# A change to a kernel

A Trainium2 kernel in Tile for eight cores. Each change is traced through the code before it is run; then its result is given, and at the end why.

## The inputs

From the reference program:

~~~python
kernel_name = 'mk_flamingo_gated_d2_seqx_r8_b66513'
~~~

The reference program's inputs, by name, type and shape, before any split over the cores:

~~~text
x: bfloat16 [4, 256, 512]
ctx_4096: bfloat16 [4, 64, 512]
g_xattn: bfloat16 [2]
g_ffn: bfloat16 [2]
L0_xattn_Wq: bfloat16 [512, 4096]
L0_xattn_bq: bfloat16 [4096]
L0_xattn_Wkv: bfloat16 [512, 2048]
L0_xattn_bkv: bfloat16 [2048]
L0_xattn_Wo: bfloat16 [4096, 512]
L0_xattn_bo: bfloat16 [512]
L0_ffn_w_gate_up: bfloat16 [2752, 512]
L0_ffn_w_down: bfloat16 [512, 1376]
L1_xattn_Wq: bfloat16 [512, 4096]
L1_xattn_Wk: bfloat16 [512, 1024]
L1_xattn_Wv: bfloat16 [512, 1024]
L1_xattn_Wo: bfloat16 [4096, 512]
L1_xattn_q_norm_w: bfloat16 [128]
L1_xattn_k_norm_w: bfloat16 [128]
L1_ffn_base_W: bfloat16 [512, 512]
L1_ffn_gate_W: bfloat16 [28, 512]
L1_ffn_lora_A: bfloat16 [28, 8, 512]
L1_ffn_lora_B: bfloat16 [28, 512, 8]
~~~

## The kernel

This version passes the check below. Parts that the changes do not touch are left out, as marked.

~~~python
import math
from contextlib import ExitStack
from concourse import bass, mybir
from concourse.libnrt import (
    PhysicalAddress,
    get_dma_mask_from_physical,
    logical_to_physical_core_id,
)
from concourse.masks import make_identity
F32 = mybir.dt.float32
BF = mybir.dt.bfloat16
AF = mybir.ActivationFunctionType
OP = mybir.AluOpType
AX = mybir.AxisListType
PAIRS = ("core_a", "core_b")
# ... lines 16 to 53 stand in the diff
        "x": (PAIRS, None, None),
        "ctx_4096": (PAIRS, None, None),
        "L0_xattn_Wq": (None, "hbm"),
        "L0_xattn_bq": ("hbm",),
        "L0_xattn_Wo": ("hbm", None),
        "L1_xattn_Wq": (None, "hbm"),
        "L1_xattn_Wk": (None, "hbm"),
        "L1_xattn_Wv": (None, "hbm"),
        "L1_xattn_Wo": ("hbm", None),
    }
def _target(arm, rank):
    chip = arm.logical - arm.logical % 8
    dst = logical_to_physical_core_id(
        (chip + rank) % 128, arm.node_id_4, trn_type="TRN2"
    )
    mask = get_dma_mask_from_physical(arm.pa.phys, dst)
    return PhysicalAddress.from_phys(dst), mask
def kernel(tc, ins, outs):
    nc = tc.nc
    out = outs[0][:]
    ins = {k: v[:] for k, v in ins.items()}
    pid = nc.partition_id()
    par = pid % 2
    POOL = mybir.EngineType.Pool
    ET = mybir.EngineType
    with ExitStack() as es:
        cp = es.enter_context(tc.tile_pool(name="const", bufs=1))
        wp = es.enter_context(tc.tile_pool(name="wts", bufs=1))
        ap = es.enter_context(tc.tile_pool(name="acts", bufs=1))
        tp = es.enter_context(tc.tile_pool(name="tmp", bufs=3))
        pa = es.enter_context(
            tc.tile_pool(name="pa", bufs=1, space=bass.MemoryType.PSUM)
        )
        ps2 = es.enter_context(tc.tile_pool(name="ps2", bufs=1, space=bass.MemoryType.PSUM))
        es.enter_context(tc.manual_schedule(engines={ET.PE, ET.Activation, ET.DVE, ET.Pool, ET.SP}))
# ... lines 89 to 92 left out
        def bank(which, shape, dt=F32):
            if which >= 4:
                return pair(which - 4, 512 if dt is F32 else 1024, dt)[:, 0, 0:shape[1]]
            return pa.tile(shape, dt, tag=f"b{which}", name=f"ps_b{which}")
        def pst(n=1024, which=None, dt=BF):
            if which is None:
                which = turn["t"]
                turn["t"] ^= 1
            return bank(which + 2, [128, n], dt)
        def acc(which=None):
            if which is None:
                which = turn["a"]
                turn["a"] ^= 1
            return bank(which, [128, 512])
        def copy(eng, dst, src):
            return eng.copy(dst, src) if eng is act else eng.tensor_copy(dst, src)
# ... lines 109 to 163 left out
        gwT = wp.tile([128, 4, 28], BF, name="gwT")
# ... lines 165 to 168 left out
        ident = cp.tile([128, 128], BF, name="ident")
        make_identity(nc, ident[:])
# ... lines 171 to 191 left out
        recv_b = ap.tile([128, 512], BF, name="recv_b")
        recv_f = [ap.tile([128, 8, 256], BF, name=f"recv_f{j}") for j in range(2)]
        for j in range(2):
            pool.memset(recv_f[j][:], 0.0)
        vz = ap.tile([128, 2, 512], BF, name="vz")
        pool.memset(vz[:], 0.0)
        wk1 = wp.tile([128, 4, 512], BF, tag="wC", name="wk1")
        wv1 = wp.tile([128, 4, 512], BF, tag="wD", name="wv1")
        wq1 = wp.tile([128, 4, 2048], BF, tag="wB", name="wq1")
        wo1 = wp.tile([128, 16, 512], BF, tag="wA", name="wo1")
        lbn = wp.tile([112, 128, 8], BF, name="lbn")
        lbp = wp.tile([112, 8, 128], BF, name="lbp")
        lb = wp.tile([112, 2, 512], BF, name="lb")
        def transpose4(dst, src, eng=dve):
            p = pst(512)
            for k in range(4):
                pe.transpose(p[:, k * 128:(k + 1) * 128], src[:, k * 128:(k + 1) * 128], ident[:])
            copy(eng, dst, p[:].rearrange("p (k t) -> p k t", k=4))
        ctxT = ap.tile([128, 4, 64], BF, name="ctxT")
        xT = ap.tile([128, 4, 2, 128], BF, tag="xv", name="xT")
        bT = cp.tile([128, 32], F32, name="bT")
        te = cp.tile([128, 4], F32, name="te")
        tg = cp.tile([128, 4], F32, name="tg")
        xb = ap.tile([128, 512], F32, name="xb")
        kT0 = ap.tile([128, 4, 64], BF, name="kT0")
        vT0 = ap.tile([128, 4, 64], BF, name="vT0")
        qT0 = ap.tile([128, 16, 2, 128], BF, tag="q", name="qT0")
        vw = ap.tile([128, 8, 512], BF, tag="vo", name="vw")
# ... lines 220 to 226 stand in the diff
            shared_outs=[recv_a[:], xs[1][:], recv_b[:], recv_f[0][:], recv_f[1][:], wgA[:], wuA[:], wdA[:], wbA[:]],
            sems=10,
        ) as cc:
            def send_partner(dst, src, slot):
                for arm in tc.SwitchCoreId([POOL]):
                    pa_, mask = _target(arm, (arm.logical % 8) ^ 1)
                    cc.remote_dma(dst, src, remote_sem=cc.sems[slot], pid=pa_.pnc, routing_id=pa_.rid, dma_engine_mask=mask)
            def recv(dst, slot):
                cc.wait_inc(cc.sems[slot], 16, acquire=[dst])
            D = {}
            def small(key, w, bufs=3):
                D[key] = t = tp.tile([128, w], F32, tag=key.rstrip("0123456789"), name=key, bufs=bufs)
                return t
            def ss(eng, o, i, a, b=None, op0=OP.mult, op1=OP.add):
                eng.tensor_scalar(o, i, a, b, op0, *(() if b is None else (op1,)))
            def t4(key, b, src, n=128):
                D[key] = p = bank(b, [128, 4 * n], BF)
                for k in range(4):
                    pe.transpose(p[:, k * n:(k + 1) * n], src[0:n, k * 128:(k + 1) * 128], ident[0:n, 0:n])
            wz = ap.tile([128, 512], BF, name="wz")
            dve.memset(wz[:], 0.0)
            D["warm"] = pair(1)[:, 0, :]
            def warm(m):
                for _ in range(m):
                    pe.matmul(D["warm"][:], wz[:, 0:128], wz[:], start=True, stop=True)
            warm(8)
            xr = {0: x_own, 1: x_oth}
            def ln_steps(pre, src):
                def b_(w):
                    D[pre, "st", w] = t = tp.tile([128, 6], F32, tag="bst", name="st")
                    dve.bn_stats(t[:], src(w)[:])
                def a_(w):
                    D[pre, "mv", w] = t = tp.tile([128, 2], F32, tag="bmv", name="mv")
                    dve.bn_aggr(t[:], D[pre, "st", w][:])
                def l_(w):
                    D[pre, "rs", w] = t = tp.tile([128, 1], F32, tag="brs", name="rs")
                    act.activation(t[:], D[pre, "mv", w][:, 1:2], AF.Ln, bias=eps5[:])
                def e_(w):
                    r = D[pre, "rs", w][:]
                    act.activation(r, r, AF.Exp, scale=-0.5)
                def x_(w):
                    D[pre, "xl", w] = t = tp.tile([128, 512], BF, tag="h", name="xl")
                    dve.tensor_scalar(t[:], src(w)[:], D[pre, "mv", w][:, 0:1], D[pre, "rs", w][:], OP.subtract, OP.mult)
                return b_, a_, l_, e_, x_
            lnz, lny = ln_steps("z", lambda w: xr[w]), ln_steps("y", lambda w: x2)
# ... lines 272 to 281 left out
            def ZT(e, b, w):
                if w == 2:
                    t4(("zt", w), b, ctx, 64)
                    warm(3)
                else:
                    t4(("zt", w), b, D["z", "xl", w])
            def ZC(e, b, w):
                copy(e, ctxT[:] if w == 2 else xT[:, :, w, :], D["zt", w][:].rearrange("p (k t) -> p k t", k=4))
            def ZR(e, b):
                D["zr"] = p = bank(b, [128, 1024], BF)
                pe.transpose(p[:, 0:32], rows[:], ident[0:32, 0:32])
            def ZRE(e, b):
                dve.tensor_copy(bT[:], D["zr"][:, 0:32])
            def ZTA(e, b):
                act.activation(te[:], gates[:], AF.Exp, scale=-2.0)
            def ZTD(e, b):
                dve.tensor_scalar(te[:], te[:], 1e30, 1.0, OP.min, OP.add)
                dve.reciprocal(te[:], te[:])
                dve.tensor_scalar(tg[:], te[:], 2.0, -1.0, OP.mult, OP.add)
            def ZXA(e, b):
                pool.tensor_scalar(xb[:], bo[:], tg[:, 0:1], None, OP.mult)
            def ZXB(e, b):
                pool.tensor_tensor(xb[:], xb[:], x_own[:], OP.add)
            def ZK(e, b, i):
                D["zk", i] = p = bank(b, [128, 512])
# ... lines 307 to 311 left out
            def ZKE(e, b, i):
                bcol = 16 + 4 * i
                dve.tensor_tensor(
                    (kT0, vT0)[i][:], D["zk", i][:, 0:256].rearrange("p (h t) -> p h t", h=4),
                    bT[:, bcol:bcol + 4].unsqueeze(2).broadcast_to([128, 4, 64]), OP.add)
            def ZQ(e, b, t):
                D["zq", t] = p = bank(b, [128, 512])
# ... lines 319 to 323 left out
            def ZQE(e, b, t):
                for j in range(2):
                    h = 2 * t + j
                    src = D["zq", t][:, j * 256:(j + 1) * 256].rearrange("p (b t) -> p b t", b=2)
                    if e is act:
                        act.activation(qT0[:, h, :, :], src, AF.Identity, bias=bT[:, h:h + 1])
                    else:
                        ss(dve, qT0[:, h, :, :], src, bT[:, h:h + 1], op0=OP.add)
            def ZS(e, b, i):
                D["zs", i] = p = bank(b, [128, 512])
# ... lines 334 to 338 left out
            def ZM(e, b, i):
                dve.tensor_reduce(small(f"zmx{i}", 8, 4)[:], z3(i), AX.X, OP.max)
            def ZU(e, b, i):
                D["zu", i] = t = tp.tile([128, 8, 64], F32, tag="f", name="sb0")
                dve.tensor_tensor(t[:], z3(i), D[f"zmx{i}"][:].unsqueeze(2).broadcast_to([128, 8, 64]), OP.subtract)
            def ZP(e, b, i):
                D["ze", i] = t = tp.tile([128, 8, 64], BF, tag="qsq", name="e0", bufs=5)
                act.activation(t[:], D["zu", i][:], AF.Exp, scale=ISQ)
            def ZSM(e, b, i):
                dve.tensor_reduce(small(f"zsm{i}", 8, 4)[:], D["ze", i][:], AX.X, OP.add)
            def ZRC(e, b, i):
                dve.reciprocal(small(f"zrc{i}", 8, 4)[:], D[f"zsm{i}"][:])
            def ZN(e, b, i):
                D["zp", i] = t = tp.tile([128, 8, 64], BF, tag="pn0", name="pn0", bufs=4)
                e.tensor_tensor(t[:], D["ze", i][:], D[f"zrc{i}"][:].unsqueeze(2).broadcast_to([128, 8, 64]), OP.mult)
            def ZNT(e, b, i):
                t4(("zn", i), b, D["zp", i][:].rearrange("p h t -> p (h t)"))
            def ZNE(e, b, i):
                copy(e, pT0[:, i // 2, i % 2 * 4:i % 2 * 4 + 4, :], D["zn", i][:].rearrange("p (k t) -> p k t", k=4))
            def ZW(e, b, j):
                D["zw", j] = p = bank(b, [128, 512])
                for i in range(2):
                    pe.matmul(p[i * 64:(i + 1) * 64, :], vT0[:, j // 2, :], wo0[:, 2 * j + i, :], start=True, stop=True)
            def ZWE(e, b, j):
                copy(e, vw[:, j, :], D["zw", j][:])
            def ZO(e, b, i):
                blk, j = divmod(i, 10)
                if j == 0:
                    D["zo", blk] = bank(b, [128, 512])
# ... lines 368 to 372 left out
            def ZSC(e, b):
                copy(e, snd_a[:], D["zo", 1][:])
            def ZSD(e, b):
                send_partner(recv_a[:], snd_a[:], 0)
            def ZRV(e, b):
                recv(recv_a[:], 0)
            def ZRI(e, b):
                pe.matmul(D["zo", 0][:], ident[:], recv_a[:], start=False, stop=True)
            def last64(q, i):
                return slice((2 * q + i) * 172 + 108, (2 * q + i) * 172 + 172)
            def FT(e, b, w):
                D["ft", w] = p = bank(b, [128, 1024], BF)
                if w == 2:
                    for r in range(8):
                        pe.transpose(p[:, r * 64:(r + 1) * 64], wdn[:, r * 172:r * 172 + 128], ident[0:64, 0:64])
                    for q in range(4):
                        for i in range(2):
                            pe.transpose(p[i * 64:(i + 1) * 64, 512 + q * 64:576 + q * 64], wdn[:, last64(q, i)], ident[0:64, 0:64])
                    return
                for x, m in ((0, 128), (1, 44)):
                    for k in range(4):
                        o = k * 172 + x * 128
                        pe.transpose(p[:, o:o + m], (wg, wu)[w][0:m, x, k * 128:(k + 1) * 128], ident[0:m, 0:m])
            def FE(e, b, w):
                p = D["ft", w]
                if w == 2:
                    copy(e, wdS[:, 0:8, :].rearrange("p c d -> p (c d)"), p[:, 0:512])
                    ss(dve, wdS[:, 8:12, :].rearrange("p c d -> p (c d)"), p[:, 512:768], fresh[:])
                else:
                    copy(e, (wgS, wuS)[w][:].rearrange("p k j -> p (k j)"), p[:, 0:688])
            sent = ((wgA, wgS, 4), (wuA, wuS, 5), (wdA, wdS, 6), (wbA, wbS, 9))
            def FS(e, b, w):
                dst, src, slot = sent[w]
                cc.remote_dma_broadcast_einops(dst[:], src[:].rearrange("p a b -> p (a b)"), remote_sem=cc.sems[slot],
                                               repeat="R p f -> S p R f")
            def FR(e, b, w):
                recv(sent[w][0][:], sent[w][2])
# ... lines 410 to 416 stand in the diff
                    for k in range(4):
                        pe.transpose(p[:, o + k * m:o + (k + 1) * m], src[:, k * 128:(k + 1) * 128], ident[0:m, 0:m])
            def WE(e, b):
                p = D["wt"]
                copy(e, wbS[:, :, 0:64], p[:, 0:256].rearrange("p (k n) -> p k n", k=4))
                copy(e, wbS[:, :, 64:92], p[:, 256:368].rearrange("p (k n) -> p k n", k=4))
                copy(e, gwT[:].rearrange("p k n -> p (k n)"), p[:, 368:480])
            def load_after(last, out, in_):
                w_ = ld(out=out, in_=in_)
                tc.add_manual_dep(w_.ins, last.ins.name,
                                  mybir.DependencyInfo(mybir.DependencyClass.Sync, mybir.DependencyReason.DATA),
                                  reason="transfers between cores go first")
            def load_kv1(last, w, m):
                for k in range(4):
                    load_after(last, w[:, k, :], kin(ins[m])[:, k, :])
            def load_l1(last):
                for q in range(4):
                    load_after(last, lbn[q * 28:(q + 1) * 28, :, :], ins["L1_ffn_lora_B"][:, q * 128:(q + 1) * 128, :])
                wq1_d = kin(ins["L1_xattn_Wq"])
                for c in range(4):
                    for k in range(4):
                        ld(out=wq1[:, k, c * 512:(c + 1) * 512], in_=wq1_d[:, k, c * 512:(c + 1) * 512])
                wo1_d = kin(ins["L1_xattn_Wo"])
                for c in range(16):
                    ld(out=wo1[:, c, :], in_=wo1_d[:, c, :])
            def LB(e, b):
                pool.tensor_copy(lbp[:], lbn[:].rearrange("e o r -> e r o"))
                for i in range(2):
                    for q in range(4):
                        ld(out=lb[:, i, q * 128:(q + 1) * 128], in_=lbp[q * 28 + i * 14:q * 28 + i * 14 + 14, :, :])
            def X2(e, b):
                load_l1(dve.scalar_tensor_tensor(x2[:], D["zo", 0][:], tg[:, 0:1], xb[:], OP.mult, OP.add))
            def YB(e, b):
                lny[0](0)
            def YA(e, b):
                lny[1](0)
            def YL(e, b):
# ... lines 454 to 478 stand in the diff
                g_mm(i, wgA, p[:, 0, :])
            def GU(e, b, i):
                g_mm(i, wuA, D["g", i][:, 1, :])
            def GS(e, b, i):
                D["sg", i] = sg = tp.tile([128, 512], F32, tag="f", name="sg")
                act.activation(sg[:], D["g", i][:, 0, :], AF.Silu)
            def GM(e, b, i):
                dve.tensor_tensor(hT[:, i * 4:i * 4 + 4, :].rearrange("p c t -> p (c t)"), D["sg", i][:], D["g", i][:, 1, :], OP.mult)
            def YD(e, b, c):
                if c == 0:
                    D["py"] = bank(b, [128, 512])
                pe.matmul(D["py"][:], hT[:, c, :], wdA[:].rearrange("p r (c d) -> p r c d", c=12)[:, :, c, :], start=c == 0, stop=c == 11)
            x3T, recv_x = [t[:, 0:256].bitcast(BF).rearrange("p (k t) -> p k t", k=4) for t in xs]
            ns = [t[:, 256:260] for t in xs]
            srcs = {0: x3T, 1: recv_x, 2: ctxT}
            x3b = ap.tile([128, 512], F32, name="x3b")
            wqk = cp.tile([128, 1], F32, name="wqk")
            b2s = cp.tile([128, 2], F32, name="b2s")
            kT1 = ap.tile([128, 4, 384], BF, tag="pk", name="kT1")
            v1 = ap.tile([128, 2, 512], BF, tag="xv", name="v1")
            qT1 = ap.tile([128, 2, 16, 128], BF, tag="q", name="qT1")
            rq = ap.tile([128, 2, 16], F32, name="rq")
            oT1 = ap.tile([128, 2, 16, 128], BF, tag="vo", name="oT1")
            snd_b = ap.tile([128, 512], BF, tag="snd", name="snd_b")
            units = [(blk, g, jj) for blk in (1, 0) for g in range(4) for jj in range(2)]
            n = len(units)
            def X3(e, b):
# ... lines 506 to 514 stand in the diff
            def LV(e, b):
                act.activation(small("lv3", 1)[:], D["sv3"][:], AF.Ln, bias=eps5[:], scale=1.0 / 512)
            def NS0(e, b):
                act.activation(ns[0][:, 0:1], D["lv3"][:], AF.Exp, scale=-0.5)
            def NS1(e, b):
                act.activation(ns[0][:, 1:2], D["lv3"][:], AF.Exp, bias=l128[:], scale=-1.0)
            def NS2(e, b):
                ss(dve, ns[0][:, 2:3], D["lv3"][:], -0.5)
            def NS3(e, b):
                ss(dve, ns[0][:, 3:4], D["lv3"][:], -0.5, lisq[:])
            def BB(e, b):
                D["b2"] = p = bank(b, [128, 1024], BF)
                pe.transpose(p[:, 0:32], rows2[:], ident[0:32, 0:32])
# ... lines 528 to 539 stand in the diff
                recv(xs[1][:], 1)
            def kv(w, which, b, weight):
                if w == 2:
                    p = bank(b, [128, 512])
                    D["k", w], D["v", w] = p[0:64, :], p[64:128, :]
                    for k in range(4):
                        for wt, o in ((wk1, "k"), (wv1, "v")):
                            pe.matmul(D[o, w], ctxT[:, k, :], wt[:, k, :], start=k == 0, stop=k == 3)
                    return
                if w == 1:
                    D[which, w] = bank(b, [128, 512])[:]
                elif which == "k":
                    p = pair(b)
                    D["k", w], D["v", w] = p[:, 0, :], p[:, 1, :]
                for k in range(4):
                    pe.matmul(D[which, w], srcs[w][:, k, :], weight[:, k, :], start=k == 0, stop=k == 3)
            def PK(e, b, w):
                kv(w, "k", b, wk1)
            def PV(e, b, w):
                kv(w, "v", b, wv1)
            def rows_of(w):
                return 64 if w == 2 else 128
            def KSQ(e, b, w):
                D["ksq", w] = t = tp.tile([128, 512], F32, tag="f", name="ksq")
                act.activation(t[0:rows_of(w), :], D["k", w], AF.Square)
            def VC(e, b, w):
                pv = D["v", w]
                if w == 2:
                    act.copy(vz[0:64, 0, :], pv)
                    act.copy(vz[64:128, 1, :], pv)
                else:
                    act.activation(v1[:, w, :], pv, AF.Copy, scale=ns[w][:, 0:1])
            def KSS(e, b, w):
                m = rows_of(w)
                dve.tensor_reduce(small(f"kss{w}", 4)[0:m, :], D["ksq", w][0:m, :].rearrange("p (h d) -> p h d", h=4), AX.X, OP.add)
            def RKL(e, b, w):
                m = rows_of(w)
                act.activation(small(f"rk{w}", 4)[0:m, :], D[f"kss{w}"][0:m, :], AF.Ln, bias=eps6[0:m, :], scale=1.0 / 128 if w == 2 else ns[w][:, 1:2])
            def RKE(e, b, w):
                r = D[f"rk{w}"][0:rows_of(w), :]
                act.activation(r, r, AF.Exp, scale=-0.5, **({} if w == 2 else {"bias": ns[w][:, 2:3]}))
            def KN(e, b, w):
                D["kn", w] = kn = tp.tile([128, 512], BF, tag="h", name="kn")
                m = rows_of(w)
                dve.tensor_tensor(kn[0:m, :].rearrange("p (h d) -> p h d", h=4), D["k", w].rearrange("p (h d) -> p h d", h=4),
                                  D[f"rk{w}"][0:m, :].unsqueeze(2).broadcast_to([m, 4, 128]), OP.mult)
            def KT(e, b, w):
                t4(("kt", w), b, D["kn", w], rows_of(w))
            def KE(e, b, w):
                p3 = D["kt", w][:].rearrange("p (h t) -> p h t", h=4)
                if w == 2:
                    ss(dve, kT1[:, :, 0:64], p3, wqk[:])
                    ss(dve, kT1[:, :, 320:384], p3, wqk[:])
                else:
                    ss(dve, kT1[:, :, 64 + w * 128:192 + w * 128], p3, wqk[:])
# ... lines 595 to 601 left out
            def QA(e, b, i):
                D["q", i] = bank(b, [128, 512])
                q_mm(i, 0)
            def QB(e, b, i):
# ... lines 606 to 608 left out
            def QE(e, b, i):
                copy(e, q_dst(i), D["q", i][:])
            def QS(e, b, i):
                D["qs", i] = sq = tp.tile([128, 512], BF, tag="qsq", name="qsq", bufs=5)
                if e is act:
                    act.activation(sq[:], D["q", i][:], AF.Square)
                else:
                    pool.tensor_tensor(sq[:], q_dst(i), q_dst(i), OP.mult)
# ... lines 617 to 619 left out
            def RM(e, b, i):
                blk, g0, g1 = rq_groups(i)
                D["rm", i] = p = bank(b, [128, 512])
# ... lines 623 to 626 left out
            def RL(e, b, i):
                blk, g0, g1 = rq_groups(i)
                act.activation(rq[:, blk, g0 * 4:g1 * 4], D["rm", i][:, 0:(g1 - g0) * 4], AF.Ln, bias=eps6[:], scale=ns[blk][:, 1:2])
            def RE(e, b, i):
                blk, g0, g1 = rq_groups(i)
                r = rq[:, blk, g0 * 4:g1 * 4]
                act.activation(r, r, AF.Exp, bias=ns[blk][:, 3:4], scale=-0.5)
            def A(e, b, u):
# ... lines 635 to 639 left out
            def M(e, b, u):
                dve.tensor_reduce(small(f"m2{u}", 2, 4)[:], D["s", u][:, :, 0:320], AX.X, OP.max)
# ... lines 642 to 644 left out
            def NB(e, b, u):
                dve.scalar_tensor_tensor(small(f"nb{u}", 2, 4)[:], D[f"m2{u}"][:], -1.0, rq_u(u), OP.mult, OP.mult)
            def E(e, b, u):
                D["pr", u] = pr = tp.tile([128, 2, 320], BF, tag="pr", name="pr", bufs=5)
                sm = small(f"sm{u}", 2, 5)
                for i in range(2):
                    act.activation(pr[:, i, :], D["s", u][:, i, 0:320], AF.Exp, bias=D[f"nb{u}"][:, i:i + 1],
                                   scale=rq_u(u)[:, i:i + 1], accum_out=sm[:, i:i + 1])
            def RC(e, b, u):
                dve.reciprocal(small(f"rc{u}", 2, 5)[:], D[f"sm{u}"][:])
            def N0(e, b, u, i=0):
                pr = D["pr", u]
                ss(e, pr[:, i, :], pr[:, i, :], D[f"rc{u}"][:, i:i + 1])
            def N1(e, b, u):
                N0(e, b, u, 1)
            def B(e, b, u):
                pr = D["pr", u][:].rearrange("p i k -> p (i k)")
                D["t", u] = p = bank(b, [128, 640], BF)
                for dcol, scol in ((0, 0), (128, 384), (256, 128), (384, 512), (512, 256)):
                    pe.transpose(p[:, dcol:dcol + 128], pr[:, scol:scol + 128], ident[:])
            def PT(e, b, u):
                D["pt", u] = pT = tp.tile([128, 640], BF, tag="pT", name="pT", bufs=4)
                dve.tensor_copy(pT[:], D["t", u][:])
            def C(e, b, u):
                blk, g, jj = units[u]
                if b is not None:
                    D["po", blk, g] = bank(b, [128, 512])
                o = D["po", blk, g][:, jj * 256:(jj + 1) * 256]
                pT, gs = D["pt", u], slice(g * 128, (g + 1) * 128)
# ... lines 674 to 679 left out
            def OV(e, b, u):
                blk, g, jj = units[u]
                h0, nh, c = (g * 4, 4, 0) if u < n - 2 else (g * 4 + jj * 2, 2, jj * 256)
                copy(e, oT1[:, blk, h0:h0 + nh, :].rearrange("p h t -> p (h t)"), D["poc", u][:, c:c + nh * 128])
            def D_(e, b, u):
                blk, g, jj = units[u]
                if b is not None:
                    D["o", blk] = bank(b, [128, 512])
                for h in range(g * 4 + jj * 2, g * 4 + jj * 2 + 2):
                    pe.matmul(D["o", blk][:], oT1[:, blk, h, :], wo1[:, h, :], start=h == 0, stop=h == 15)
            def SB(e, b):
                copy(e, snd_b[:], D["o", 1][:])
                send_partner(recv_b[:], snd_b[:], 2)
            def RB(e, b):
                recv(recv_b[:], 2)
            def XB(e, b):
                ss(pool, x3b[:], recv_b[:], tg[:, 1:2])
                pool.tensor_tensor(x3b[:], x3b[:], x3[:], OP.add)
            steps = {f.__name__.rstrip("_"): f for f in (
                ZB, ZA, ZL, ZE, ZX, ZT, ZC, ZR, ZRE, ZTA, ZTD, ZXA, ZXB, ZK, ZKE, ZQ, ZQE, ZS, ZM, ZU, ZP, ZSM, ZRC, ZN, ZNT, ZNE,
                ZW, ZWE, ZO, ZSC, ZSD, ZRV, ZRI, FT, FE, FS, FR, WM, WT, WE, LB, YB, YA, YL, YE, YX, TLS, TLE, YT, YC, GG, GU, GS, GM, YD,
                X3, NMU, XC, SQV, LV, BB, BBS, XT, XE, SEND, RECV, PK, PV, KSQ, VC, KSS, RKL, RKE, KN, KT, KE,
                QA, QB, QE, QS, RM, RL, RE, A, M, NB, E, RC, N0, N1, B, PT, C, OV, D_, SB, RB, XB)}
            steps.update(NS0=NS0, NS1=NS1, NS2=NS2, NS3=NS3, X3=X3, X2=X2)
            x3 = ap.tile([128, 512], F32, name="x3")
            engines = {"A": act, "D": dve, "P": pool, "T": pe, "-": None}
            for entry in SCHEDULE.split():
                f, arg, eng, b = entry.split(":")
                steps[f](engines[eng], int(b) if b else None, *([int(arg)] if arg else []))
            q0 = D["o", 0]
            def warm4(n, b):
                p = acc(b)
                for _ in range(n):
                    pe.matmul(p[:], ident[:], wo1[:, 0, :], start=True, stop=True)
            x4 = ap.tile([128, 512], F32, tag="r24", name="x4")
# ... lines 715 to 724 stand in the diff
            rs4 = tp.tile([128, 1], F32, tag="rs4", name="rs4")
# ... lines 726 to 754 stand in the diff
            hlT = tp.tile([112, 2, 128], BF, tag="hlT", name="hlT")
            warm4(2, 1)
# ... lines 757 to 777 stand in the diff
                    for j in range(2):
                        nc.sync.dma_start(out=of[:, 0, cols[j]], in_=y[j][:])
                    for j in range(2):
                        cc.wait_inc(cc.sems[(3, 7)[j]], 7 * 8, acquire=[recv_f[j][:]])
                        nc.sync.dma_start(out=of[:, 1:8, cols[j]], in_=recv_f[j][:, 1:8, :])
                else:
                    pa_, mask = _target(arm, 0)
                    engs = [e for e in range(16) if mask >> e & 1][:8]
                    for j in range(2):
                        cc.remote_dma(recv_f[j][:, me, :], y[j][:], remote_sem=cc.sems[(3, 7)[j]], local_sem=cc.sems[8], pid=pa_.pnc,
                                      routing_id=pa_.rid, dma_engine_mask=sum(1 << e for e in engs))
                    cc.wait_inc(cc.sems[8], 16, acquire_for_writing=[y[0][:], y[1][:]], block_collective=True)
~~~

## The check

Each version is built for the chip and then run in the instruction-level simulator with its race detector on. The run must end, and the outputs must be finite and agree with the reference within bounds. A version can fail by a data race, a semaphore race, a deadlock, NaN or inf, wrong values, a read of memory that it has not written, or a refusal by the build. The simulator fills memory that was never written with NaN and refuses most reads of bytes that still belong to an earlier tile. Tile gives a tile its slot at its first write; tiles of one tag take their slots in the order in which the code first writes them, while other ready work may be reordered; a deadlock over slots is found when the kernel is built.

## Change 1, to the kernel above

~~~diff
--- before.py
+++ after.py
@@ -16,38 +16,39 @@
 ISQ = 128.0 ** -0.5
 SCHEDULE = """
 ZB:0:D: ZB:1:D: ZT:2:T:3 ZA:0:D: ZA:1:D: ZL:0:A: ZL:1:A: ZE:0:A: ZE:1:A: ZX:0:D: ZX:1:D: ZT:0:T:2 ZC:2:A: ZT:1:T:1
-ZC:0:A: ZR::T:3 ZC:1:D: ZRE::D: ZQ:0:T:1 ZQ:2:T:3 ZQE:0:A: ZQ:1:T:2 ZQE:2:A: ZTA::A: ZK:0:T:1 ZTD::D: ZQE:1:A:
-ZQ:3:T:3 ZKE:0:D: ZXA::P: ZQ:4:T:1 ZQE:3:A: ZXB::P: ZQ:5:T:2 ZQE:4:A: ZS:2:T:3 ZQE:5:A: ZS:0:T:1 ZM:2:D: ZQ:6:T:0
-ZM:0:D: ZQ:7:T:2 ZU:2:D: ZQE:6:A: ZU:0:D: ZP:2:A: ZK:1:T:3 ZQE:7:D: ZP:0:A: FT:1:T:1 FT:0:T:0 ZSM:2:D: FE:1:A:
-ZS:3:T:2 ZKE:1:D: ZS:1:T:5 FE:0:A: FT:2:T:4 ZM:3:D: FS:0:P: ZRC:2:D: ZW:1:T:0 ZU:3:D: ZN:2:P: ZW:3:T:3 ZWE:1:A:
-ZW:2:T:1 ZM:1:D: ZW:0:T:2 ZP:3:A: BB::T:0 ZWE:3:D: ZWE:0:A: ZSM:3:D: ZWE:2:A: ZW:4:T:3 ZW:5:T:2 BBS::D: ZWE:4:A:
-ZNT:2:T:1 ZRC:3:D: ZU:1:D: ZN:3:P: ZWE:5:A: ZW:7:T:3 ZNE:2:D: ZP:1:A: ZW:6:T:0 ZSM:0:D: WT::T:1 ZWE:7:A: ZNT:3:T:2
-ZSM:1:D: WE::A: ZO:10:T:5 ZO:11:T: ZRC:0:D: ZNE:3:D: ZO:12:T: ZN:0:P: ZWE:6:A: ZRC:1:D: ZO:13:T: FE:2:D: ZO:14:T:
-ZO:15:T: ZN:1:P: ZO:16:T: ZO:17:T: ZNT:0:T:0 ZSC::A: ZNE:0:D: ZNT:1:T:2 FR:0:-: ZSD::P: ZO:00:T:0 ZNE:1:D: FS:1:P:
-ZO:01:T: FS:2:P: ZO:02:T: ZO:03:T: ZO:04:T: ZO:05:T: ZO:06:T: ZO:07:T: ZRV::-: ZRI::T: WM:0:T:2 X2::D: WM:1:T:1 YB::D:
-WM:2:T:0 YA::D: PK:2:T:1 YL::A: YE::A: YX::D: TLS::A: WM:3:T:0 YT::T:2 VC:2:A: YC::D: GG:0:T:1 KSQ:2:A: FR:1:-:
-KSS:2:D: GU:0:T: GG:1:T:0 GS:0:A: GM:0:D: GU:1:T: GG:2:T:1 GS:1:A: FR:2:-: GM:1:D: GU:2:T: YD:0:T:2 LB::P: GS:2:A:
-YD:1:T: YD:2:T: TLE::A: GM:2:D: YD:3:T: YD:4:T: YD:5:T: YD:6:T: YD:7:T: YD:8:T: RKL:2:A: YD:9:T: RKE:2:A: YD:10:T:
-KN:2:D: YD:11:T: X3::D: KT:2:T:1 KE:2:D: NMU::D: XC::D: SQV::A: XT::T:1 LV::A: XE::D: NS0::A: NS1::A: NS2::D: NS3::D:
-PK:0:T:1 SEND::-: PV:0:T: QA:01:T:1 KSQ:0:A: RECV::-: FS:3:P: PK:1:T:2 VC:0:A: KSS:0:D: RKL:0:A: QA:10:T:0 KSQ:1:A:
-QB:10:T: RKE:0:A: KSS:1:D: QA:11:T:3 QS:10:A: QE:10:D: QB:01:T: RKL:1:A: KN:0:D: QB:11:T: RKE:1:A: FR:3:-: QE:01:A:
-QA:12:T:0 KN:1:D: QE:11:A: QS:01:P: KT:0:T:1 KT:1:T:2 KE:0:D: QB:12:T: KE:1:D: QS:11:P: QA:13:T:1 QE:12:D: A:0:T:1
-A:2:T:0 QS:12:P: M:0:D: RM:11:T:0 RM:10:T:2 PV:1:T:3 RL:11:A: RL:10:A: M:2:D: RE:11:A: RE:10:A: QB:13:T: NB:0:D:
-NB:2:D: VC:1:A: QA:00:T:2 QE:13:D: E:0:A: QB:00:T: QS:13:P: QA:03:T:1 QE:00:D: E:2:A: A:1:T:1 RC:0:D: QB:03:T: N1:0:D:
-QS:00:P: M:1:D: RM:12:T:2 QE:03:A: QA:02:T:3 RC:2:D: NB:1:D: N0:2:D: RL:12:A: N0:0:P: A:3:T:0 N1:2:D: E:1:A: RM:00:T:2
-B:2:T:1 M:3:D: QB:02:T: QS:03:P: PT:2:D: RE:12:A: B:0:T:0 RL:00:A: RC:1:D: A:4:T:1 NB:3:D: QE:02:A: N0:1:D: PT:0:D:
-C:2:T:2 RE:00:A: N1:1:D: QS:02:P: E:3:A: C:0:T:0 M:4:D: B:1:T:3 NB:4:D: PT:1:D: E:4:A: RM:02:T:1 A:5:T:0 RC:3:D:
-N1:3:D: N0:3:P: C:1:T: M:5:D: OV:1:A: A:6:T:1 RC:4:D: NB:5:D: N1:4:D: RL:02:A: B:3:T:3 N0:4:P: M:6:D: E:5:A: D:0:T:0
-D:1:T: PT:3:D: NB:6:D: B:4:T:1 RE:02:A: RC:5:D: E:6:A: N1:5:D: A:7:T:0 N0:5:P: PT:4:D: C:3:T: M:7:D: C:4:T:1 OV:3:A:
-A:10:T:1 RC:6:D: NB:7:D: N1:6:D: B:5:T:3 N0:6:P: E:7:A: M:10:D: D:2:T: D:3:T: PT:5:D: NB:10:D: B:6:T:2 RC:7:D: E:10:A:
-N1:7:D: N0:7:P: A:8:T:0 PT:6:D: C:5:T: M:8:D: C:6:T:2 OV:5:A: B:7:T:3 RC:10:D: NB:8:D: N1:10:D: A:9:T:1 N0:10:P:
-E:8:A: PT:7:D: D:4:T: M:9:D: D:5:T: B:10:T:3 NB:9:D: RC:8:D: E:9:A: N0:8:D: A:11:T:0 N1:8:D: PT:10:D: C:7:T: M:11:D:
-B:8:T:1 OV:7:A: C:10:T:3 RC:9:D: A:13:T:1 NB:11:D: N1:9:D: N0:9:P: E:11:A: PT:8:D: D:6:T: M:13:D: D:7:T: B:9:T:1
-NB:13:D: RC:11:D: SB::A: N0:11:D: C:8:T:2 N1:11:D: E:13:A: PT:9:D: A:12:T:0 B:11:T:0 M:12:D: C:9:T: PT:11:D: OV:9:A:
-A:14:T:1 NB:12:D: RC:13:D: C:11:T: M:14:D: E:12:A: N0:13:P: D:8:T:2 OV:11:D: D:9:T: RB::-: XB::P: NB:14:D: RC:12:D:
-A:15:T:0 N1:13:D: E:14:A: N0:12:D: D:10:T: N1:12:D: M:15:D: D:11:T: B:12:T:3 RC:14:D: NB:15:D: N1:14:D: E:15:A:
-B:13:T:0 N0:14:D: PT:12:D: B:14:T:1 PT:13:D: C:12:T:3 PT:14:D: C:13:T: RC:15:D: C:14:T:1 N0:15:D: OV:13:A: N1:15:D:
-B:15:T:0 OV:14:D: D:12:T: PT:15:D: D:13:T: C:15:T:0 D:14:T: OV:15:A: D:15:T:
+ZC:0:A: ZR::T:3 ZC:1:D: ZRE::D: ZQ:1:T:1 ZQ:3:T:3 ZQE:1:D: ZQ:0:T:2 ZQE:3:D: ZTA::A: ZTD::D: ZK:0:T:1 ZQE:0:A:
+ZQ:2:T:3 ZKE:0:D: ZXA::P: ZQ:5:T:1 ZQE:2:A: ZXB::P: ZK:1:T:2 ZQE:5:A: ZS:0:T:3 ZKE:1:D: ZS:2:T:0 ZM:0:D: ZQ:4:T:1
+ZM:2:D: ZQ:7:T:2 ZU:0:D: ZQE:4:A: ZU:2:D: ZP:0:A: ZQ:6:T:3 ZQE:7:D: ZP:2:A: FT:1:T:0 ZSM:0:D: ZQE:6:A: BB::T:2 FE:1:D:
+ZW:1:T:1 ZW:0:T:5 BBS::D: ZWE:1:A: ZS:3:T:3 ZSM:2:D: ZS:1:T:2 ZWE:0:A: FT:0:T:1 ZM:3:D: ZW:3:T:0 FE:0:A: ZRC:2:D:
+ZU:3:D: ZW:2:T:5 ZN:2:P: FT:2:T:4 ZWE:3:A: ZM:1:D: ZP:3:A: ZW:4:T:3 FS:0:P: FE:2:D: ZNT:2:T:0 ZWE:2:A: ZW:5:T:1
+ZSM:3:D: ZWE:4:A: ZWE:5:A: ZNE:2:D: ZW:6:T:3 ZRC:3:D: ZRC:0:D: ZW:7:T:5 ZN:3:D: ZWE:6:A: ZN:0:P: WT::T:1 ZO:10:T:0
+ZWE:7:A: ZU:1:D: ZNT:3:T:3 WE::A: ZO:11:T: ZNE:3:D: ZO:12:T: ZNT:0:T:2 ZP:1:A: ZO:13:T: ZNE:0:D: ZO:14:T: ZSM:1:D:
+ZO:15:T: ZO:16:T: ZO:17:T: ZRC:1:D: ZO:00:T:2 ZN:1:D: ZSC::A: ZO:01:T: FR:0:-: ZO:02:T: ZO:03:T: ZSD::P: ZNT:1:T:0
+FS:1:P: FS:2:P: ZNE:1:D: ZO:04:T: ZO:05:T: ZO:06:T: ZO:07:T: ZRV::-: ZRI::T: WM:0:T:0 X2::D: WM:1:T:1 WM:2:T:0 YB::D:
+WM:3:T:2 YA::D: PK:2:T:0 YL::A: YE::A: YX:1:D: TLS::A: YX:0:D: YT:1:T:2 YT:0:T:1 YC:1:D: YC:0:D: KSQ:2:A: GG:1:T:1
+VC:2:A: KSS:2:D: FR:1:-: GU:1:T: GG:0:T:0 GS:1:A: GM:1:D: GU:0:T: GG:2:T:1 GS:0:A: GM:0:D: FR:2:-: GU:2:T: YD:0:T:1
+GS:2:A: YD:1:T: LB::P: YD:2:T: TLE::A: GM:2:D: YD:3:T: YD:4:T: YD:5:T: YD:6:T: YD:7:T: YD:8:T: RKL:2:A: YD:9:T:
+RKE:2:A: YD:10:T: KN:2:D: YD:11:T: WM:4:T:2 X3::D: WM:5:T:3 KT:2:T:2 NMU::D: XC:1:D: WM:6:T:1 SQV::A: XC:0:D: KE:2:D:
+XT:1:T:3 XT:0:T:0 WM:7:T:1 XE:1:A: XE:0:D: LV::A: PK:0:T:1 NS0::A: NS3::D: NS1::A: NS2::D: SEND::-: QA:01:T:1 QB:01:T:
+PV:0:T: QE:01:A: QS:01:P: RECV::-: PK:1:T:1 KSQ:0:A: VC:0:A: KSS:0:D: FS:3:P: QA:10:T:0 KSQ:1:A: QA:13:T:3 RKL:0:A:
+KSS:1:D: QB:13:T: RKE:0:A: KN:0:D: RKL:1:A: QA:11:T:2 QE:13:A: QB:11:T: RKE:1:A: QS:13:P: KT:0:T:3 KN:1:D: QE:11:A:
+QB:10:T: FR:3:-: KE:0:D: KT:1:T:1 QS:11:P: QS:10:A: QE:10:D: QA:03:T:2 QA:12:T:3 KE:1:D: RM:10:T:0 A:0:T:1 RL:10:A:
+QB:12:T: M:0:D: RE:10:A: A:1:T:0 QE:12:A: RM:11:T:0 QB:03:T: NB:0:D: M:1:D: E:0:A: QS:12:P: QA:02:T:3 QE:03:D:
+QB:02:T: RL:11:A: NB:1:D: QS:03:P: RC:0:D: A:2:T:1 E:1:A: N0:0:D: QE:02:D: PV:1:T:0 M:2:D: QS:02:P: RE:11:A: RM:12:T:3
+VC:1:A: A:3:T:0 RC:1:D: NB:2:D: N1:0:D: QA:00:T:2 N0:1:D: E:2:A: M:3:D: B:0:T:0 QB:00:T: N1:1:D: PT:0:D: B:1:T:1
+RL:12:A: RC:2:D: QE:00:A: NB:3:D: A:4:T:1 N1:2:D: N0:2:P: PT:1:D: RM:02:T:3 RE:12:A: C:0:T:0 E:3:A: M:4:D: C:1:T:
+QS:00:P: B:2:T:1 NB:4:D: OV:1:D: E:4:A: A:5:T:0 RC:3:D: PT:2:D: D:0:T:0 N0:3:P: M:5:D: RM:00:T:1 RL:02:A: C:2:T:2
+RL:00:A: RC:4:D: A:6:T:1 NB:5:D: RE:02:A: N1:4:D: N0:4:P: E:5:A: N1:3:D: D:1:T: M:6:D: B:3:T:1 NB:6:D: B:4:T:3 PT:3:D:
+RE:00:A: E:6:A: A:7:T:0 RC:5:D: PT:4:D: N0:5:P: C:3:T: N1:5:D: C:4:T:3 M:7:D: OV:3:A: A:8:T:1 RC:6:D: B:5:T:1 NB:7:D:
+N1:6:D: N0:6:P: E:7:A: M:8:D: D:2:T: D:3:T: PT:5:D: B:6:T:2 NB:8:D: RC:7:D: E:8:A: N1:7:D: A:9:T:0 N0:7:P: PT:6:D:
+C:5:T: M:9:D: C:6:T:2 OV:5:A: A:10:T:1 RC:8:D: NB:9:D: N1:8:D: N0:8:P: B:7:T:1 E:9:A: M:10:D: D:4:T: D:5:T: PT:7:D:
+NB:10:D: RC:9:D: A:11:T:0 N1:9:D: E:10:A: N0:9:P: B:8:T:1 M:11:D: C:7:T: PT:8:D: OV:7:A: B:9:T:3 NB:11:D: RC:10:D:
+A:12:T:1 E:11:A: N1:10:D: N0:10:P: PT:9:D: D:6:T: M:12:D: D:7:T: B:10:T:3 RC:11:D: NB:12:D: SB::A: N1:11:D: N0:11:P:
+A:13:T:0 PT:10:D: E:12:A: C:8:T:2 M:13:D: C:9:T: B:11:T:3 OV:9:D: C:10:T:0 A:14:T:1 NB:13:D: PT:11:D: E:13:A: D:8:T:2
+RC:12:D: M:14:D: N0:12:P: C:11:T: D:9:T: N1:12:D: RB::-: OV:11:A: NB:14:D: RC:13:D: N1:13:D: XB::P: A:15:T:0 E:14:A:
+N0:13:D: D:10:T: M:15:D: B:12:T:0 B:13:T:3 NB:15:D: PT:12:D: E:15:A: D:11:T: PT:13:D: C:12:T:0 RC:14:D: N0:14:D:
+C:13:T: N1:14:D: RC:15:D: B:14:T:3 N0:15:D: OV:13:A: N1:15:D: PT:14:D: B:15:T:1 D:12:T: PT:15:D: C:14:T:3 C:15:T:1
+OV:14:A: D:13:T: OV:15:D: D:14:T: D:15:T:
 """
 def input_shard_spec():
     return {
@@ -220,7 +221,7 @@
         pT0 = ap.tile([128, 2, 8, 128], BF, tag="pk", name="pT0")
         snd_a = ap.tile([128, 512], BF, tag="snd", name="snd_a")
         x2 = ap.tile([128, 512], F32, tag="r24", name="x2")
-        x2T = ap.tile([128, 4, 128], BF, tag="x24", name="x2T")
+        x2T = [ap.tile([128, 2, 128], BF, tag=f"x24{h}", name=f"x2T{h}") for h in range(2)]
         hT = ap.tile([128, 12, 128], BF, name="hT")
         with tc.collective(
             replica_groups=[list(range(8))],
@@ -410,7 +411,7 @@
             def WM(e, b, i):
                 p = bank(b, [128, 512])
                 for _ in range(2):
-                    pe.matmul(p[:], wz[:, 0:128], wz[:], start=True, stop=True)
+                    pe.matmul(p[:, 0:384], wz[:, 0:128], wz[:, 0:384], start=True, stop=True)
             def WT(e, b):
                 D["wt"] = p = bank(b, [128, 1024], BF)
                 for src, m, o in ((wb, 64, 0), (la, 28, 256), (gw, 28, 368)):
@@ -454,25 +455,31 @@
                 lny[2](0)
             def YE(e, b):
                 lny[3](0)
-            def YX(e, b):
-                lny[4](0)
+            def YX(e, b, h):
+                D["xl2", h] = t = tp.tile([128, 256], BF, tag="hh", name="xl2", bufs=4)
+                dve.tensor_scalar(t[:], x2[:, h * 256:(h + 1) * 256], D["y", "mv", 0][:, 0:1], D["y", "rs", 0][:], OP.subtract, OP.mult)
             def TLS(e, b):
                 act.preload_act_table_set("silu_and_others")
             def TLE(e, b):
                 act.preload_act_table_set("natural_log_exp_and_others")
-            def YT(e, b):
-                t4("yt", b, D["y", "xl", 0])
-            def YC(e, b):
-                copy(e, x2T[:], D["yt"][:].rearrange("p (k t) -> p k t", k=4))
+            def half_t(src, b):
+                p = bank(b, [128, 256], BF)
+                for k in range(2):
+                    pe.transpose(p[:, k * 128:(k + 1) * 128], src[:, k * 128:(k + 1) * 128], ident[:])
+                return p
+            def YT(e, b, h):
+                D["yt", h] = half_t(D["xl2", h], b)
+            def YC(e, b, h):
+                copy(e, x2T[h][:], D["yt", h][:].rearrange("p (k t) -> p k t", k=2))
             def g_mm(i, w, p):
                 wv = w[:].rearrange("p r (k j) -> p r k j", k=4)
                 for c in range(4):
                     for k in range(4):
                         if i < 2:
-                            pe.matmul(p[:, c * 128:(c + 1) * 128], wv[:, i * 4 + c, k, 0:128], x2T[:, k, :], start=k == 0, stop=k == 3)
+                            pe.matmul(p[:, c * 128:(c + 1) * 128], wv[:, i * 4 + c, k, 0:128], x2T[k // 2][:, k % 2, :], start=k == 0, stop=k == 3)
                             continue
                         for x in range(2):
-                            pe.matmul(p[x * 64:(x + 1) * 64, c * 128:(c + 1) * 128], wv[:, 2 * c + x, k, 108:172], x2T[:, k, :],
+                            pe.matmul(p[x * 64:(x + 1) * 64, c * 128:(c + 1) * 128], wv[:, 2 * c + x, k, 108:172], x2T[k // 2][:, k % 2, :],
                                       start=k == 0, stop=k == 3)
             def GG(e, b, i):
                 D["g", i] = p = pair(b)
@@ -506,9 +513,14 @@
                 dve.scalar_tensor_tensor(x3[:], D["py"][:], tg[:, 2:3], x2[:], OP.mult, OP.add, accum_out=small("sx3", 1)[:])
             def NMU(e, b):
                 ss(dve, small("nmu3", 1)[:], D["sx3"][:], -1.0 / 512)
-            def XC(e, b):
-                D["xl"] = t = tp.tile([128, 512], BF, tag="h", name="xl3")
-                ss(dve, t[:], x3[:], D["nmu3"][:], op0=OP.add)
+            def centre(e, dst, src, nmu):
+                if e is act:
+                    act.activation(dst, src, AF.Identity, bias=nmu)
+                else:
+                    ss(dve, dst, src, nmu, op0=OP.add)
+            def XC(e, b, h):
+                D["xl", h] = t = tp.tile([128, 256], BF, tag="hh", name="xl3", bufs=4)
+                centre(e, t[:], x3[:, h * 256:(h + 1) * 256], D["nmu3"][:])
             def SQV(e, b):
                 jk3 = tp.tile([128, 512], F32, tag="f", name="jk3")
                 act.activation(jk3[:], x3[:], AF.Square, bias=D["nmu3"][:], accum_out=small("sv3", 1)[:])
@@ -528,12 +540,10 @@
             def BBS(e, b):
                 dve.tensor_copy(b2s[:], D["b2"][:, 0:2])
                 dve.tensor_tensor(wqk[:], b2s[:, 0:1], b2s[:, 1:2], OP.mult)
-            def XT(e, b):
-                D["xt"] = p = bank(b, [128, 512], BF)
-                for k in range(4):
-                    pe.transpose(p[:, k * 128:(k + 1) * 128], D["xl"][:, k * 128:(k + 1) * 128], ident[:])
-            def XE(e, b):
-                dve.tensor_copy(x3T, D["xt"][:].rearrange("p (k t) -> p k t", k=4))
+            def XT(e, b, h):
+                D["xt", h] = half_t(D["xl", h], b)
+            def XE(e, b, h):
+                copy(e, x3T[:, 2 * h:2 * h + 2, :], D["xt", h][:].rearrange("p (k t) -> p k t", k=2))
             def SEND(e, b):
                 send_partner(xs[1][:], xs[0][:], 1)
             def RECV(e, b):
@@ -715,10 +725,14 @@
             sx = tp.tile([128, 1], F32, tag="sx", name="sx")
             nmu = tp.tile([128, 1], F32, tag="nmu", name="nmu")
             dve.scalar_tensor_tensor(x4[:], q0[:], tg[:, 1:2], x3b[:], OP.mult, OP.add, accum_out=sx[:])
-            warm4(5, 1)
+            warm4(4, 1)
             dve.tensor_scalar(nmu[:], sx[:], -1.0 / 512, None, OP.mult)
-            xl4 = tp.tile([128, 512], BF, tag="h", name="xl4")
-            dve.tensor_scalar(xl4[:], x4[:], nmu[:], None, OP.add)
+            xl4 = [tp.tile([128, 256], BF, tag="hh", name="xl4", bufs=4) for _ in range(2)]
+            for h, e in enumerate((dve, act)):
+                centre(e, xl4[h][:], x4[:, h * 256:(h + 1) * 256], nmu[:])
+            x4T = [ap.tile([128, 2, 128], BF, tag=f"x24{h}", name=f"x4T{h}") for h in range(2)]
+            for h, e in enumerate((dve, act)):
+                copy(e, x4T[h][:], half_t(xl4[h], 2 + h)[:].rearrange("p (k t) -> p k t", k=2))
             sv = tp.tile([128, 1], F32, tag="sv", name="sv")
             jk = tp.tile([128, 512], F32, tag="f", name="jk")
             act.activation(jk[:], x4[:], AF.Square, bias=nmu[:], accum_out=sv[:])
@@ -726,29 +740,26 @@
             act.activation(rs4[:], sv[:], AF.Ln, bias=eps5[:], scale=1.0 / 512)
             act.activation(rs4[:], rs4[:], AF.Exp, scale=-0.5)
             rh = tp.tile([128, 3], F32, tag="rh", name="rh")
-            x4T = ap.tile([128, 4, 128], BF, tag="x24", name="x4T")
-            transpose4(x4T[:], xl4)
             dve.tensor_scalar(rh[:, 1:2], rs4[:], -1.0, None, OP.mult)
             dve.tensor_scalar(rh[:, 2:3], rs4[:], tg[:, 3:4], None, OP.mult)
-            warm4(2, 1)
-            pl, pf = acc(0), pst(512, None, F32)
+            warm4(1, 1)
+            pl, pf, lg = acc(0), bank(2, [128, 512]), bank(3, [128, 28])
             w4 = wbA[:].rearrange("p r (k n) -> p r k n", k=4)
             for k in range(4):
-                pe.matmul(pl[:, 224:252], x4T[:, k, :], gwT[:, k, :], start=k == 0, stop=k == 3)
+                pe.matmul(lg[:], x4T[k // 2][:, k % 2, :], gwT[:, k, :], start=k == 0, stop=k == 3)
             for k in range(4):
-                pe.matmul(pl[:, 0:224], x4T[:, k, :], w4[:, :, k, 64:92], start=k == 0, stop=k == 3)
+                pe.matmul(pl[:, 0:224], x4T[k // 2][:, k % 2, :], w4[:, :, k, 64:92], start=k == 0, stop=k == 3)
             for k in range(4):
-                pe.matmul(pf[:], x4T[:, k, :], w4[:, :, k, 0:64], start=k == 0, stop=k == 3)
-            lg = pl[:, 224:252]
+                pe.matmul(pf[:], x4T[k // 2][:, k % 2, :], w4[:, :, k, 0:64], start=k == 0, stop=k == 3)
             m8 = tp.tile([128, 8], F32, tag="m8", name="m8")
-            dve.max(m8[:], lg)
+            dve.max(m8[:], lg[:])
             nm = tp.tile([128, 1], F32, tag="nm", name="nm")
             dve.tensor_scalar(nm[:], m8[:, 0:1], rh[:, 1:2], None, OP.mult)
             ex = tp.tile([128, 28], F32, tag="ex", name="ex")
-            act.activation(ex[:], lg, AF.Exp, bias=nm[:], scale=rs4[:])
+            act.activation(ex[:], lg[:], AF.Exp, bias=nm[:], scale=rs4[:])
             gm = tp.tile([128, 28], F32, tag="gm", name="gm")
             gs_ = tp.tile([128, 1], F32, tag="gs", name="gs")
-            dve.scalar_tensor_tensor(gm[:], lg, m8[:, 1:2], ex[:], OP.is_ge, OP.mult, accum_out=gs_[:])
+            dve.scalar_tensor_tensor(gm[:], lg[:], m8[:, 1:2], ex[:], OP.is_ge, OP.mult, accum_out=gs_[:])
             hl = tp.tile([128, 28, 8], BF, tag="hl", name="hl")
             dve.tensor_tensor(hl[:], pl[:, 0:224].rearrange("p (e r) -> p e r", r=8),
                               gm[:].unsqueeze(2).broadcast_to([128, 28, 8]), OP.mult)
@@ -757,21 +768,22 @@
             gr = tp.tile([128, 1], F32, tag="gr", name="gr")
             dve.reciprocal(gr[:], gs_[:])
             dve.scalar_tensor_tensor(gr[:], gr[:], 2.0, rh[:, 2:3], OP.mult, OP.mult)
-            p = pst(512)
+            p = bank(3, [128, 256], BF)
             hl2 = hl[:].rearrange("p e r -> p (e r)")
             for i in range(2):
                 pe.transpose(p[0:112, i * 128:(i + 1) * 128], hl2[:, i * 112:(i + 1) * 112], ident[:])
-            dve.tensor_copy(hlT[:], p[0:112, 0:256].rearrange("p (i t) -> p i t", i=2))
-            base = ap.tile([128, 512], F32, tag="snd", name="base")
-            dve.scalar_tensor_tensor(base[:], pf[:], rh[:, 2:3], x4[:], OP.mult, OP.add)
+            act.copy(hlT[:], p[0:112, 0:256].rearrange("p (i t) -> p i t", i=2))
+            base = [ap.tile([128, 256], F32, name=f"base{j}") for j in range(2)]
+            cols = [slice(j * 256, (j + 1) * 256) for j in range(2)]
+            for j in range(2):
+                dve.scalar_tensor_tensor(base[j][:], pf[:, cols[j]], rh[:, 2:3], x4[:, cols[j]], OP.mult, OP.add)
             y = [ap.tile([128, 256], BF, name=f"y{j}") for j in range(2)]
             for j in range(2):
                 p = pair(j)
                 for i in range(2):
-                    pe.matmul(p[:, 0, 0:256], hlT[:, i, :], lb[:, i, j * 256:(j + 1) * 256], start=i == 0, stop=i == 1)
-                dve.scalar_tensor_tensor(y[j][:], p[:, 0, 0:256], gr[:], base[:, j * 256:(j + 1) * 256], OP.mult, OP.add)
+                    pe.matmul(p[:, 0, 0:256], hlT[:, i, :], lb[:, i, cols[j]], start=i == 0, stop=i == 1)
+                dve.scalar_tensor_tensor(y[j][:], p[:, 0, 0:256], gr[:], base[j][:], OP.mult, OP.add)
             of = out.rearrange("b s d -> (b s) d").rearrange("(r p) d -> p r d", p=128)
-            cols = [slice(j * 256, (j + 1) * 256) for j in range(2)]
             for arm in tc.SwitchCoreId([POOL, ET.SP]):
                 me = arm.logical % 8
                 if me == 0:
~~~

### Trace

1. The hunks in order.
 - SCHEDULE: all issue orders after its first line; PSUM tags b0 to b3, pairs 0 and 1 (banks 4 and 5 are the first halves of the pairs), tags f, qsq, pr, pT, pn0. WM:4 to WM:7 are new; YX, YT, YC, XC, XT and XE take a half index.
 - x2T becomes two [128, 2, 128] tiles, tags x240 and x241.
 - WM writes 384 of 512 columns.
 - YX/YT/YC by halves, tag hh with 4 slots, `half_t`; `g_mm` indexes `x2T[k // 2][:, k % 2, :]`.
 - `centre`, XC by halves in hh; XT/XE by halves into x3T.
 - Tail: xl4 and x4T halves, banks 2 and 3, `lg` in its own bank 3.
 - Tail: `p` in bank 3, hlT on ScalarE, base as two tiles, `cols` moved up.

2. Does the first part of the schedule reuse a bank too early? ZS:0 takes b3 after ZQE:2 has read ZQ:2; ZS:2 takes b0. FT:1 takes b0 after ZM:2 and ZU:2. BB takes b2 after ZQE:7; ZS:1 takes b2 after BBS. ZW:0, ZW:2 and ZW:7 take pair 1, each after ZWE of the one before; ahead of them only the warm tile held it, and its last printed use is in ZT:2. FT:2 takes pair 0 and FE:2 reads it. ZO:10 takes b0 after ZNE:2; ZNT:0 takes b2 after ZU:1; ZO:00 takes b2 after ZNE:0; ZNT:1 takes b0 after ZSC. Each reader precedes the next writer in the list, so no wait points backwards.

3. Are the data ready? ZNE and the ZW transposed layout place heads 2j, 2j+1 in slot j, so ZS:0 and ZS:2 want the first four ZQ groups. The body of ZS is left out, but ZQE:1, 3, 0, 2 all precede ZS:0, and ZQE:4, 5, 6, 7 precede ZS:3. ZKE:1 precedes ZW:1. ZWE:0 and ZNE:2 precede ZO:10; ZNE:3 precedes ZO:14; ZNE:1 precedes ZO:04. Closed as far as the lines show.

4. Middle part. PK:2 puts k and v of the context in b0, and KN:2 reads `D["k", w]` late. Is b0 taken in between? YT uses b2 and b1; GG:0 uses pair 0, not b0; YD uses b1. The next b0 writer is XT:0, after KN:2 and VC:2. YD:0 takes b1 after YC:0; WM:6 takes b1 after X3 has read `D["py"]`. GG:2 takes pair 1 after GM:1. KT:2 takes b2 after WM:4, and QA:11 takes b2 after KE:2. FR:0, FR:1 and FR:2 precede GG:1, GU:1 and YD:0. GM:0, GM:1 and GM:2 precede YD:0, 4 and 8.

5. Halves. `D["y", "mv", 0]` and `D["y", "rs", 0]` are made by YA, YL and YE, before YX. With k = 0, 1, 2, 3, `k // 2, k % 2` gives (0,0), (0,1), (1,0), (1,1), which is the old column order: half h covers columns 256h to 256h+255. XE:1 writes `x3T[:, 2:4, :]` on ScalarE and XE:0 writes `x3T[:, 0:2, :]` on VectorE, before PK:0 and SEND. NS0 to NS3 all precede SEND. The table sets: TLS, then SiLU, then TLE before RKL:2 and LV. Closed.

6. Transfers. The list order is FS:0, FR:0, ZSD, FS:1, FS:2, ZRV, FR:1, FR:2, SEND, RECV, FS:3, FR:3, SB, RB, each receive after the matching send on all cores. The slots (4, 0, 5, 6, 1, 9, 2) are not altered, so no increments become confusable. The sources: FE:0 precedes FS:0, FE:1 and FE:2 precede FS:1 and FS:2, WE precedes FS:3.

7. Tag qsq has 5 slots, and QS now runs 01, 13, 11, 10, 12, 03, 02, 00. Can the sixth, QS:03, get a slot? QS:01 is read only by a block-0 RM, apparently RM:00, which follows QS:00; `rq_groups` is left out. Were slots taken in strict rotation, QS:03 on GpSimd would wait for QS:01, whose reader waits for QS:00, behind QS:03 on GpSimd: a cycle. Tile, however, allocates from a pool of free slots. RM:10 and RM:11 stand before QS:03 and release 10 and 11. After QS:02 the live ones are 01, 13, 12, 03, 02: exactly 5. RM:12 then releases 12 and 13 before QS:00. The count fits, with no slack.

8. QS on GpSimd reads `q_dst(i)`, in SBUF, after QE:01, QE:13, QE:11, QE:12, QE:03, QE:02 and QE:00; QS:10 reads PSUM on ScalarE. No GpSimd operand lies in PSUM, which the Trainium skill's PSUM page forbids. ZN:3 and ZN:1 move to VectorE on SBUF tiles.

9. Attention. PK:1 takes b1 after QE:01; KT:1 takes b1 after KN:1; KT:0 takes b3 after QE:13. KE:0, KE:1 and KE:2 precede A:0. A:2 takes a pair after E:0, A:3 after E:1, and so on to A:15 after E:13. PV:1 takes b0 after RL:11; B:0 takes b0 after VC:1. RE:10, RE:11, RE:12 precede NB:0, NB:2, NB:4; RE:00 precedes NB:8; RE:02 precedes NB:12.

10. Output banks. D:0 takes b0 after OV:1 and holds it to SB; only then does C:10 take b0. C:8 takes b2 after OV:7, and D:8 takes b2 after OV:9, holding it to the tail. At the end C:14 takes b3 after PT:14 and C:15 takes b1 after PT:15; OV:14 and OV:15 read separate `D["poc", u]`. N0 and N1 precede B for every unit, and E never runs more than 5 pr tiles ahead: before E:11, B:9 is issued. Closed.

11. Tail. `half_t(xl4[0], 2)` follows the read of q0 in b2; `half_t(xl4[1], 3)` follows OV:14. warm4 uses b1 after OV:15. pf takes b2 and lg b3 after the copies to x4T; pl takes b0 after OV:13. `p` takes b3 after max, Exp and the gate have read lg. Every accumulation group has a bank of its own, so no `start` clears another's bits: the Trainium skill's PSUM page makes a first matmul clear a whole 2 KiB bank over its quadrants. Transposes write all that hlT's copy reads, partitions 0 to 111.

12. Operands. `centre` on ScalarE is Identity with a [128, 1] bias, SBUF to SBUF. The base step has one PSUM input and one SBUF input; the y step likewise. `cols` is assigned before the base step that uses it and remains for the output DMAs. The base pair is named per j with no tag, like y and recv_f, whose pairs live at once.

13. Space: hh adds 4 × 512 B; base leaves the snd slot (2048 to 1024 B) and adds 2 × 1024 B. That is 3072 B per partition. The total cannot be formed because allocations are left out; the growth is small.

14. Weighing: no fault follows from the printed lines. The riskiest access is QS:03's slot in qsq, closed by allocation from the free pool with RM:10 and RM:11 ahead of it. What remains open is the unseen space total and hidden helper bodies. The forecast is a pass.

Verdict before the run: it passes the check (chance of passing: 79 in 100).

### Result

The version passed the check.

## Why change 1 passed

A near version failed with a data race:

~~~text
concourse.bass_interp.WorkerRaceCondition: Worker process crashed during simulation: 1 (exit code 1), 2 (exit code 1), 3 (exit code 1), 5 (exit code 1), 6 (exit code 1), 7 (exit code 1), 8 (exit code 1)
Worker 1 raised bass_rust.RaceCondition: Multi-core race on wuA_166: prior op issued by core 4, current op issued by core 0 (detected on core 0)
READ(wuA_166) without proper synchronization with prior op WRITE(wuA_166) that updates collective_5_88 to 12, but this READ only waited on collective_5_88 >= 0.
[cut]
~~~

From that version to this one:

~~~diff
--- before.py
+++ after.py
@@ -27,5 +27,5 @@
 FS:1:P: FS:2:P: ZNE:1:D: ZO:04:T: ZO:05:T: ZO:06:T: ZO:07:T: ZRV::-: ZRI::T: WM:0:T:0 X2::D: WM:1:T:1 WM:2:T:0 YB::D:
 WM:3:T:2 YA::D: PK:2:T:0 YL::A: YE::A: YX:1:D: TLS::A: YX:0:D: YT:1:T:2 YT:0:T:1 YC:1:D: YC:0:D: KSQ:2:A: GG:1:T:1
-VC:2:A: KSS:2:D: GU:1:T: FR:1:-: GG:0:T:0 GS:1:A: GM:1:D: GU:0:T: GG:2:T:1 GS:0:A: GM:0:D: FR:2:-: GU:2:T: YD:0:T:1
+VC:2:A: KSS:2:D: FR:1:-: GU:1:T: GG:0:T:0 GS:1:A: GM:1:D: GU:0:T: GG:2:T:1 GS:0:A: GM:0:D: FR:2:-: GU:2:T: YD:0:T:1
 GS:2:A: YD:1:T: LB::P: YD:2:T: TLE::A: GM:2:D: YD:3:T: YD:4:T: YD:5:T: YD:6:T: YD:7:T: YD:8:T: RKL:2:A: YD:9:T:
 RKE:2:A: YD:10:T: KN:2:D: YD:11:T: WM:4:T:2 X3::D: WM:5:T:3 KT:2:T:2 NMU::D: XC:1:D: WM:6:T:1 SQV::A: XC:0:D: KE:2:D:
~~~

The riskiest point is the first read of `wuA`. Peers push it into each core through `FS:1`, using slot 5 of `sent`. `FR` is only `recv(...)`, that is `cc.wait_inc(cc.sems[slot], 16, acquire=[dst])`. It halts no engine; it binds this core's later accesses of the buffer to the count, not its earlier ones. So `FR:1` must come in the list before the first `GU`.

The change reorders the gate work, so that first `GU` is now `GU:1`, and the list reads `FR:1:-: GU:1:T: GG:0:T:0`. `GU:0` and `GU:2` follow. The old kernel had `FR:1` ahead of its first, `GU:0`.

The near version differs only in that pair: `GU:1:T: FR:1:-:`. Its message fits. The read of `wuA_166` on core 0 waited on `collective_5_88 >= 0`, that is for nothing, while a push from core 4 had raised the count to 12 of the 16. The message does not name the reading instruction; it is likely a matmul of `GU:1`, since `g_mm(i, wuA, ...)` reads `wuA` there and the other two come after the declaration.

The rule is how `cc.wait_inc` works, as stated above; the list order comes from the code. `wgA` and `wdA` are guarded alike: `FR:0` precedes `GG:1`, `FR:2` precedes `YD:0`.

On a chip. No chip run of this version is shown, and a pass in the simulator leaves that open.

The trace in hindsight. The forecast was right. Step 4 decided it: "FR:0, FR:1 and FR:2 precede GG:1, GU:1 and YD:0" is exactly the order whose loss broke the near version, though step 14 ranked the qsq slot as the riskier place. Step 13's 3072 B recounts: 2048 + 2048 - 1024. Steps 3, 7 and 9 rested partly on left-out bodies (`ZS`, `rq_groups`, `A`); step 7 also assumed free-pool slots rather than strict rotation. The pass settles that the kernel builds without a slot deadlock and that it fits in space.

To carry over. When a schedule change alters which consumer of a peer-written buffer comes first, find that new first reader and check that the `cc.wait_inc` acquiring the buffer is traced before it; the declaration protects only later accesses.
